# Moving the GNN weight loads to the Activation queue and preparing the edge-window offsets earlier

A Trainium2 kernel in raw Bass, reviewed for correctness before it was run.

## The reference

~~~python
import numpy as np
import jax
import jax.numpy as jnp
def _softmax(x, axis=-1):
    return jax.nn.softmax(x, axis=axis)
def _gelu(x):
    return jax.nn.gelu(x, approximate=True)
def _silu(x):
    return jax.nn.silu(x)
def _sigmoid(x):
    return jax.nn.sigmoid(x)
def _layernorm(x, axis=-1, eps=1e-05):
    m = jnp.mean(x, axis=axis, keepdims=True)
    v = jnp.var(x, axis=axis, keepdims=True)
    return (x - m) / jnp.sqrt(v + eps)
def _scatter_add(tgt, idx, src, axis=0):
    return tgt.at[idx].add(src)
def _segment_sum(src, seg, n):
    return jax.ops.segment_sum(src, seg, n)
kernel_name = 'mk_gnn_ffn_d1_gnn_r8_61d928'
def setup_inputs(seed: int=0):
    np.random.seed(seed)
    _w = jnp.asarray
    def _rec_inputs():
        import jax
        import jax.numpy as jnp
        _gk = jax.random.key(seed)
        x = -0.0003713 + 1 * jax.random.normal(jax.random.fold_in(_gk, 1), (6250, 256), jnp.float32)
        src = jax.random.randint(jax.random.fold_in(_gk, 2), (200000,), 0, 6250, jnp.int32)
        dst = jax.random.randint(jax.random.fold_in(_gk, 3), (200000,), 0, 6250, jnp.int32)
        _o = jnp.argsort(dst, stable=True)
        src = src[_o]
        dst = dst[_o]
        return (x, src, dst)
    x, src, dst = _rec_inputs()
    def _L0_gnn_setup():
        import jax, jax.numpy as jnp
        import numpy as np
        N_NODES = 6250
        N_EDGES = 200000
        IN_FEATS = 256
        HIDDEN = 512
        OUT_FEATS = 256
        EPS = 0.0
        key = jax.random.key(seed)
        ks = jax.random.split(key, 6)
        x = jax.random.normal(ks[0], (N_NODES, IN_FEATS), dtype=jnp.float32)
        edge_row = jax.random.randint(ks[1], (N_EDGES,), 0, N_NODES, dtype=jnp.int32)
        edge_col = jax.random.randint(ks[2], (N_EDGES,), 0, N_NODES, dtype=jnp.int32)
        W1 = jax.random.uniform(ks[3], (IN_FEATS, HIDDEN), dtype=jnp.float32, minval=-1.0 / np.sqrt(IN_FEATS), maxval=1.0 / np.sqrt(IN_FEATS))
        b1 = jnp.zeros((HIDDEN,), dtype=jnp.float32)
        W2 = jax.random.uniform(ks[4], (HIDDEN, OUT_FEATS), dtype=jnp.float32, minval=-1.0 / np.sqrt(HIDDEN), maxval=1.0 / np.sqrt(HIDDEN))
        b2 = jnp.zeros((OUT_FEATS,), dtype=jnp.float32)
        return {'x': x, 'edge_row': edge_row, 'edge_col': edge_col, 'W1': W1, 'b1': b1, 'W2': W2, 'b2': b2}
    _L0_gnn_all = _L0_gnn_setup()
    _L0_gnn_in = {k: v for k, v in _L0_gnn_all.items() if k in ('W1', 'b1', 'W2', 'b2')}
    del _L0_gnn_all
    def _L0_ffn_setup():
        import jax, jax.numpy as jnp
        import numpy as np
        B, S, H, F, E, K = (8, 512, 256, 512, 16, 2)
        EPS = 1e-05
        key = jax.random.key(seed)
        ks = jax.random.split(key, 9)
        sc = 0.02
        return {'x': jax.random.normal(ks[0], (B, S, H), dtype=jnp.float32), 'gate_w': jax.random.normal(ks[1], (H, E), dtype=jnp.float32) * sc, 'gate_b': jnp.zeros((E,), dtype=jnp.float32), 'w1': jax.random.normal(ks[2], (E, H, F), dtype=jnp.float32) * sc, 'b1': jnp.zeros((E, F), dtype=jnp.float32), 'w2': jax.random.normal(ks[3], (E, F, H), dtype=jnp.float32) * sc, 'b2': jnp.zeros((E, H), dtype=jnp.float32), 'gamma': jnp.ones((H,), dtype=jnp.float32), 'beta': jnp.zeros((H,), dtype=jnp.float32)}
    _L0_ffn_all = _L0_ffn_setup()
    _L0_ffn_in = {k: v for k, v in _L0_ffn_all.items() if k in ('gate_w', 'gate_b', 'w1', 'b1', 'w2', 'b2', 'gamma', 'beta')}
    del _L0_ffn_all
    return {'x': x, 'src': src, 'dst': dst, 'L0_gnn_W1': _L0_gnn_in['W1'], 'L0_gnn_b1': _L0_gnn_in['b1'], 'L0_gnn_W2': _L0_gnn_in['W2'], 'L0_gnn_b2': _L0_gnn_in['b2'], 'L0_ffn_gate_w': _L0_ffn_in['gate_w'], 'L0_ffn_gate_b': _L0_ffn_in['gate_b'], 'L0_ffn_w1': _L0_ffn_in['w1'], 'L0_ffn_b1': _L0_ffn_in['b1'], 'L0_ffn_w2': _L0_ffn_in['w2'], 'L0_ffn_b2': _L0_ffn_in['b2'], 'L0_ffn_gamma': _L0_ffn_in['gamma'], 'L0_ffn_beta': _L0_ffn_in['beta']}
def reference(x, src, dst, L0_gnn_W1, L0_gnn_b1, L0_gnn_W2, L0_gnn_b2, L0_ffn_gate_w, L0_ffn_gate_b, L0_ffn_w1, L0_ffn_b1, L0_ffn_w2, L0_ffn_b2, L0_ffn_gamma, L0_ffn_beta):
    import jax
    import jax.numpy as jnp
    def _L0_gnn_ref(x, edge_row, edge_col, W1, b1, W2, b2):
        import jax, jax.numpy as jnp
        import numpy as np
        N_NODES = 6250
        N_EDGES = 200000
        IN_FEATS = 256
        HIDDEN = 512
        OUT_FEATS = 256
        EPS = 0.0
        agg = jax.ops.segment_sum(x[edge_col], edge_row, num_segments=N_NODES)
        h = agg + (1.0 + EPS) * x
        h = h @ W1 + b1
        out = h @ W2 + b2
        return out
    def _L0_ffn_ref(x, gate_w, gate_b, w1, b1, w2, b2, gamma, beta):
        import jax, jax.numpy as jnp
        import numpy as np
        B, S, H, F, E, K = (8, 512, 256, 512, 16, 2)
        EPS = 1e-05
        gate_logits = x @ gate_w + gate_b
        topk_vals, topk_idx = jax.lax.top_k(gate_logits, K)
        topk_w = jax.nn.softmax(topk_vals, axis=-1)
        h = jax.nn.relu(jnp.einsum('bsh,ehf->bsef', x, w1) + b1)
        expert_out = jnp.einsum('bsef,efh->bseh', h, w2) + b2
        sel = jnp.take_along_axis(expert_out, topk_idx[:, :, :, None], axis=2)
        moe = jnp.sum(topk_w[..., None] * sel, axis=2)
        y = x + moe
        mu = jnp.mean(y, axis=-1, keepdims=True)
        var = jnp.var(y, axis=-1, keepdims=True)
        return (y - mu) / jnp.sqrt(var + EPS) * gamma + beta
    x = x + _L0_gnn_ref(_layernorm(x, axis=-1), src, dst, L0_gnn_W1, L0_gnn_b1, L0_gnn_W2, L0_gnn_b2)
    x = x + _L0_ffn_ref(_layernorm(x, axis=-1)[None], L0_ffn_gate_w, L0_ffn_gate_b, L0_ffn_w1, L0_ffn_b1, L0_ffn_w2, L0_ffn_b2, L0_ffn_gamma, L0_ffn_beta)[0]
    return x
_drawn_inputs = setup_inputs
def setup_inputs(seed=0):
    import zlib
    import numpy as np
    out = dict(_drawn_inputs(seed))
    spreads = {'L0_gnn_b1': (0.0, 0.283),
     'L0_gnn_b2': (0.0, 0.1),
     'L0_ffn_gate_b': (0.0, 0.364),
     'L0_ffn_b1': (0.0, 0.8),
     'L0_ffn_b2': (0.0, 0.343),
     'L0_ffn_gamma': (1.0, 0.2),
     'L0_ffn_beta': (0.0, 0.1)}
    factors = {'L0_ffn_w1': 2.882}
    for name, (base, spread) in spreads.items():
        noise = np.random.default_rng([zlib.crc32(name.encode()), seed]).standard_normal(out[name].shape)
        drawn = base * np.exp(spread * noise) if base else spread * noise
        out[name] = jnp.asarray(drawn.astype(out[name].dtype))
    for name, factor in factors.items():
        out[name] = (out[name] * factor).astype(out[name].dtype)
    return out
~~~

## The kernel before

This version passed the check below.

Parts that the change does not touch are left out, as marked.

~~~python
import concourse.bass as bass
from concourse import mybir
from contextlib import ExitStack
def prog(nc, x, src, dst, W1, b1, W2, b2, gate_w, gate_b, ew1, eb1, ew2, eb2, gamma, beta, out, list_d, off_d, slots_d, eo_d, xb_d, yn_d):
    fp32, fp16, i32 = mybir.dt.float32, mybir.dt.float16, mybir.dt.int32
    ALU, ACT, AX = mybir.AluOpType, mybir.ActivationFunctionType, mybir.AxisListType
    DS = bass.ds
    N, F = x.shape
    E = src.shape[0]
    HID = W1.shape[1]
    NP, NT = 125, 50
    BN = 314
    NS = -(-N // BN)
    NB = NS * NT
    EC = E // NP
    C = 2048
    LEVELS = 7
    BASE = 128
    SENTINEL = (NB + 50 + BASE) << 16
    K = 2
    WIN = 128 * K
    LAST_START = 128 * C - WIN
    HH, HL = 32, 32
    HP = 400
    PIECES = EC // HP
    UP = 2.0 ** 11
    GU = 10
    OR = 5
    AR = 2
    HJ = 4
    EPS = 1e-5
    X, EH = ew1.shape[0], ew1.shape[2]
    KT = 2 * NT
    NCH = (KT * NP + X * 127) // 128
    HA = EH // 128
    GR = 5
    FH = F // 128
    EARLY = 30
    LR = 4
    CU = 8
    kept, kept2 = [], []
    ctx = ExitStack()
    with ctx:
        def sb(name, shape, dt):
            return ctx.enter_context(nc.sbuf_tensor(name, shape, dt))
        def sem(name):
            return ctx.enter_context(nc.semaphore(name))
        XN, XS = 13056, NT * F
# ... lines 49 to 102 left out
        wf = sb("wf", [128, FH, F], fp32)
        w1s = keys[0][:, 0:FH * HID].rearrange("p (a n) -> p a n", a=FH)
        w2s = keys[1][:, 0:FH * HID].rearrange("p (a n) -> p a n", a=HID // 128)
        w1T = keys[0][:, FH * HID:2 * FH * HID].rearrange("p (a n) -> p a n", a=HID // 128)
        b1c = sb("b1c", [128, HID // 128], fp32)
        b2r = sb("b2r", [1, F], fp32)
        ones = sb("ones", [1, 128], fp32)
        cnt = sb("cnt", [HH, HL], fp32)
# ... lines 111 to 114 left out
        rnd = sb("rnd", [1, 8], i32)
        offrow = sb("offrow", [1, HH * HL], i32)
        yn = halves[0:NP, :, :].rearrange("p a n -> p (a n)").bitcast(fp32).rearrange("p (t f) -> p t f", t=NT)
        area = arena[:, 0:XN]
# ... lines 119 to 132 left out
        WN = FH * EH + HA * F
# ... lines 134 to 169 left out
        GB = (0, 1, 4, 5, 6)
# ... lines 171 to 176 left out
        ps = ctx.enter_context(nc.psum_tensor("ps", [128, 8, 512], fp32))
# ... lines 178 to 188 left out
        s_cnt, s_base, s_mx, s_mxT, s_rounds = sem("s_cnt"), sem("s_base"), sem("s_mx"), sem("s_mxT"), sem("s_rounds")
        s_offi, s_offd, s_offrow = sem("s_offi"), sem("s_offd"), sem("s_offrow")
        s_rows, s_signed, s_T, s_Tdone, s_R = sem("s_rows"), sem("s_signed"), sem("s_T"), sem("s_Tdone"), sem("s_R")
        s_Tup, s_Rup = sem("s_Tup"), sem("s_Rup")
        s_listed, s_list, s_out = sem("s_listed"), sem("s_list"), sem("s_out")
        s_x, s_diag, s_folded = sem("s_x"), sem("s_diag"), sem("s_folded")
        s_var, s_std, s_ln = sem("s_var"), sem("s_std"), sem("s_ln")
# ... lines 196 to 199 left out
        s_started = sem("s_started")
        s_round, s_offnew, s_tabs = sem("s_round"), sem("s_offnew"), sem("s_tabs")
        s_w, s_w1T, s_w1Te, s_wf, s_wfe = sem("s_w"), sem("s_w1T"), sem("s_w1Te"), sem("s_wf"), sem("s_wfe")
        s_hst, s_lin, s_x1 = sem("s_hst"), sem("s_lin"), sem("s_x1")
        s_zero, s_z, s_gw, s_gam, s_con2 = sem("s_zero"), sem("s_z"), sem("s_gw"), sem("s_gam"), sem("s_con2")
# ... lines 205 to 225 left out
        def over(t):
            return (XN + XS + (t + 1) * F - 1 - (XN + 2 * XS - X * WN)) // WN
        def later(lv):
            return range(EARLY + 4 * (lv - 1), min(EARLY + 4 * lv, NT))
        def experts(j, count, engine):
            _, values = nc.values_load_multi_w_load_instructions(
# ... lines 232 to 234 left out
        def _(pool):
# ... lines 236 to 256 left out
            with pool.Fori(0, NT - 1, 2) as t:
                for u in range(2):
                    low_half(t + u, u)
            pool.wait_ge(s_list, 32)
            nc.gpsimd.iota(firsts, pattern=[[512, NB]], base=512 * BASE, channel_multiplier=0,
                           allow_small_or_imprecise_dtypes=True).then_inc(s_firsts, 1)
# ... lines 263 to 287 left out
                    nc.gpsimd.indirect_dma_start(
                        out=slots_d, out_offset=bass.IndirectOffsetOnAxis(ap=posi[:, c:c + 1], axis=0),
                        in_=yn[:, t, :], in_offset=None).then_inc(s_scat[over(t)], 16)
            def store(j, u):
                pool.wait_ge(s_eo, j + 1 + LR)
                pool.dma_start(eo_d[DS(j * 128, 128), :], eo[:, u, :]).then_inc(s_store[u], 16)
            with pool.Fori(0, NCH - 2, 2) as j:
                for u in range(2):
                    store(j + u, u)
            store(NCH - 1, 0)
            pool.wait_ge(s_store[0], 16 * (NCH // 2 + 1))
            pool.wait_ge(s_store[1], 16 * (NCH // 2))
            for t in range(NT):
                if t >= 2 * GR:
                    pool.wait_ge(s_used, t - 2 * GR + 1)
                for k in range(2):
                    nc.gpsimd.indirect_dma_start(
                        out=got[t % (2 * GR)][:, k, :], out_offset=None, in_=eo_d,
                        in_offset=bass.IndirectOffsetOnAxis(ap=posi[:, k * NT + t:k * NT + t + 1], axis=0)
                        ).then_inc(s_got[t % (2 * GR)], 16)
        @block.sync
        def _(sp):
            sp.dma_start(dsts, dst.rearrange("(p j) -> p j", p=NP)).then_inc(s_dst, 16)
            sp.dma_start(srcs, src.rearrange("(p j) -> p j", p=NP)).then_inc(s_src, 16)
            sp.dma_start(x_sb[:, :, :], x.rearrange("(p t) f -> p t f", t=NT)).then_inc(s_x, 16)
            sp.dma_start(gw[:, :, :], gate_w.rearrange("(a p) e -> p a e", p=128)).then_inc(s_gw, 16)
            sp.dma_start(gb[:, :], gate_b.rearrange("(a n) -> a n", a=1).to_broadcast([NP, X])).then_inc(s_gw, 16)
            sp.wait_ge(s_z, 1)
            sp.dma_start(slots_d.rearrange("(j p) f -> p j f", p=128),
                         zeros[:, :].rearrange("p (a f) -> p a f", a=1).to_broadcast([128, NCH, F])).then_inc(s_zero, 16)
            sp.wait_ge(s_offi, 1)
            sp.dma_start(off_d.rearrange("(h l) -> h l", h=HH), offi[:, :]).then_inc(s_offd, 16)
            sp.wait_ge(s_offd, 16)
            sp.dma_start(offrow[:, :], off_d.rearrange("(a n) -> a n", a=1)).then_inc(s_offrow, 16)
            sp.wait_ge(s_offrow, 16)
            def weigh(w, e, lo):
                for a in range(2):
                    sp.wait_ge(s_sq, 2 * (lo + e) + a + 1)
                    sp.dma_start(sqs[a], w[DS(e, 1), a * w.shape[1] // 2:(a + 1) * w.shape[1] // 2, :].rearrange(
                        "e (p c) n -> p (e c n)", p=128)).then_inc(s_sqld[a], 16)
            sp.wait_ge(s_zero, 16)
            sp.wait_ge(s_hist, PIECES)
            with sp.Fori(0, X) as e:
                weigh(ew1, e, 0)
            with sp.Fori(0, X) as e:
                weigh(ew2, e, X)
            sp.wait_ge(s_sq, 4 * X + 1)
            sp.dma_start(sqs[0][:, 0:X * HA], eb1.rearrange("e (c n) -> (e c) n", c=128 // X)
                         ).then_inc(s_sqld[0], 16)
            for h in range(2):
                cols = slice(h * C // 2, (h + 1) * C // 2)
                sp.wait_ge(s_listed, 2 * h + 2)
                sp.dma_start(list_d.rearrange("(p c) w -> p c w", p=128)[:, cols, :], listed[:, cols, :]).then_inc(s_list, 16)
            sp.wait_ge(s_list, 32)
            sp.dma_start(w1s, W1.rearrange("(a p) n -> p a n", p=128)).then_inc(s_w, 16)
            sp.dma_start(w2s, W2.rearrange("(a p) n -> p a n", p=128)).then_inc(s_w, 16)
            with nc.allow_non_contiguous_dma(reason="512 numbers, once"):
                sp.dma_start(b1c[:, :], b1.rearrange("(a p) -> p a", p=128)).then_inc(s_w, 16)
            sp.dma_start(b2r[:, :], b2.rearrange("(a n) -> a n", a=1)).then_inc(s_w, 16)
            sp.wait_ge(s_rounds, 1)
            rounds = sp.value_load(rnd[0:1, 4:5], min_val=1, max_val=E // WIN + 1)
            with sp.Fori(0, rounds) as r:
                sp.wait_ge(s_offnew, r + 1)
                sp.sem_inc(s_started, 1)
                with sp.Fori(0, NB // GU // 2) as g:
                    _, starts = nc.values_load_multi_w_load_instructions(
                        offrow[0:1, DS(g * 2 * GU, 2 * GU)], engines=[mybir.EngineType.SP], min_val=0, max_val=LAST_START)
                    for v in range(2 * GU):
                        sp.wait_ge(s_oh, r * NB + g * 2 * GU + v + 1)
                        sp.dma_start(win[:, v % GU, :, :].rearrange("p k w -> p (k w)"),
                                     list_d[DS(starts[v], WIN), :].rearrange("(p k) w -> p (k w)", p=128)
                                     ).then_inc(s_win[v % GU], 16)
                sp.drain().then_inc(s_round, 1)
            sp.wait_ge(s_hst, NT)
            sp.dma_start(gam[:, :], gamma.rearrange("(a n) -> a n", a=1).to_broadcast([NP, F])).then_inc(s_gam, 16)
            sp.dma_start(bet[:, :], beta.rearrange("(a n) -> a n", a=1).to_broadcast([NP, F])).then_inc(s_gam, 16)
            sp.dma_start(b1r, eb1.rearrange("e (a n) -> (e a) n", a=HA)).then_inc(s_b1r, 16)
            sp.wait_ge(s_yn, NT)
            sp.dma_start(yn_d.rearrange("(p t) f -> p t f", t=NT), yn).then_inc(s_parked, 16)
            sp.wait_ge(s_xb, NT)
            sp.dma_start(xb_d.rearrange("(p t) f -> p t f", t=NT), x_sb).then_inc(s_parked, 16)
            sp.wait_ge(s_erow, 1)
            sp.wait_ge(s_scales, 1)
            sp.wait_ge(s_yn, NT)
            def stage_weights(e, u):
                sp.wait_ge(s_wlo, e + 1)
                sp.dma_start(staged[u][:, 0:FH * EH].rearrange("p (a n) -> p a n", a=FH),
                             ew1[DS(e, 1), :, :].rearrange("e (a p) n -> p (e a) n", p=128)).then_inc(s_stg[u], 16)
                sp.dma_start(staged[u][:, FH * EH:].rearrange("p (a n) -> p a n", a=HA),
                             ew2[DS(e, 1), :, :].rearrange("e (a p) n -> p (e a) n", p=128)).then_inc(s_stg[u], 16)
            stage_weights(0, 0)
            stage_weights(1, 1)
            sp.wait_ge(s_parked, 32)
            with sp.Fori(2, 8 - 1, 2) as e:
                for u in range(2):
                    stage_weights(e + u, u)
            for e in range(8, X):
                tiles = sum(over(t) == e for t in range(NT))
                if tiles:
                    sp.wait_ge(s_scat[e], 16 * 2 * tiles)
                stage_weights(e, e % 2)
            def load(j, u):
                sp.wait_ge(s_ct, j + 1)
                sp.dma_start(xr[:, u, :], slots_d[DS(j * 128, 128), :]).then_inc(s_xld[u], 16)
            with sp.Fori(0, NCH - LR, LR) as j:
                for u in range(LR):
                    load(j + u, u)
            load(NCH - 1, 0)
            sp.wait_ge(s_ffn, NCH + 2)
            def reload(g, h):
                cols = DS(g * GR, GR)
                sp.dma_start(yn[:, cols, :], yn_d.rearrange("(p t) f -> p t f", t=NT)[:, cols, :]).then_inc(s_back[h], 16)
                sp.dma_start(x_sb[:, cols, :], xb_d.rearrange("(p t) f -> p t f", t=NT)[:, cols, :]).then_inc(s_back[h], 16)
            def put(g):
                sp.wait_ge(s_fin, g + 1)
                cols = DS(g * GR, GR)
                sp.dma_start(out.rearrange("(p t) f -> p t f", t=NT)[:, cols, :], yn[:, cols, :]).then_inc(s_out, 16)
            reload(0, 0)
            reload(1, 1)
            with sp.Fori(1, NT // GR // 2) as g:
                for h in range(2):
# ... lines 409 to 415 left out
        def _(dve):
            V = nc.vector
# ... lines 418 to 429 left out
            dve.wait_ge(s_const, 10)
            for lv in range(LEVELS + 1):
                link(V.tensor_scalar(bit[:, :], rown[:, :], lv, 1, ALU.logical_shift_right, ALU.bitwise_and))
                link(V.tensor_scalar(sign[:, lv:lv + 1], bit[:, :], -2.0, 1.0, ALU.mult, ALU.add))
            link(V.tensor_tensor(toggle[:, 1:], sign[:, 0:LEVELS], sign[:, 1:], ALU.mult))
            def split(whole, quotient, rest, t1):
# ... lines 436 to 505 left out
            def exchange(source, sz, k, both, other=None):
                join()
                target = keys[1 - state[0]]
                if both:
                    i, o = (a.rearrange("p (m d q w k) -> p m d q w k", d=2, q=sz // (2 * k), w=2, k=k)
                            for a in (source, target[:, :]))
                    for d in range(2):
                        a, b = i[:, :, d, :, 0, :], i[:, :, d, :, 1, :]
                        after(V.tensor_tensor(o[:, :, d, :, 0, :], a, b, ALU.max if d else ALU.min))
                        after(V.tensor_tensor(o[:, :, d, :, 1, :], a, b, ALU.min if d else ALU.max))
                else:
                    i, o = (a.rearrange("p (q w k) -> p q w k", w=2, k=k) for a in (source, target[:, :]))
                    a, b = i[:, :, 0, :], i[:, :, 1, :]
                    if other is not None:
                        b = other.rearrange("p (q k) -> p q k", k=k)
                    after(V.tensor_tensor(o[:, :, 0, :], a, b, ALU.min))
                    after(V.tensor_tensor(o[:, :, 1, :], a, b, ALU.max))
                state[0] = 1 - state[0]
            def now():
                return keys[state[0]][:, :]
            def halves_exchange(k, s_done, source=None, other=None, ready=None, finished=None):
                H = C // 2
                begin = state[0]
                for h in range(2):
                    if ready:
                        ready(h)
                    at, dist = begin, k
                    while dist:
                        join()
                        ps_in = dist == k and source is not None
                        i = (source if ps_in else keys[at])[:, h * H:(h + 1) * H].rearrange("p (q w k) -> p q w k", w=2, k=dist)
                        o = keys[1 - at][:, h * H:(h + 1) * H].rearrange("p (q w k) -> p q w k", w=2, k=dist)
                        a, b = i[:, :, 0, :], i[:, :, 1, :]
                        if ps_in:
                            b = other[:, h * H // 2:(h + 1) * H // 2].rearrange("p (q k) -> p q k", k=dist)
                        after(V.tensor_tensor(o[:, :, 0, :], a, b, ALU.min))
                        after(V.tensor_tensor(o[:, :, 1, :], a, b, ALU.max))
                        at, dist = 1 - at, dist // 2
                    join()
                    if finished:
                        finished(h, keys[at], keys[1 - at])
                    else:
                        V.tensor_copy(bit[0:1, :], rown[0:1, :]).then_inc(s_done, 1)
                state[0] = at
            def list_half(h, a, b):
                cols = slice(h * C // 2, (h + 1) * C // 2)
                dve.wait_ge(s_sq, 4 * X + 3)
                link(V.tensor_scalar(b[:, cols].bitcast(i32), a[:, cols].bitcast(i32), 7, None, ALU.logical_shift_right))
                V.tensor_copy(listed[:, cols, 0], b[:, cols].bitcast(i32)).then_inc(s_listed, 1)
                link(V.tensor_scalar(a[:, cols].bitcast(i32), a[:, cols].bitcast(i32), 127, None, ALU.bitwise_and))
                V.tensor_copy(listed[:, cols, 1], a[:, cols].bitcast(i32)).then_inc(s_listed, 1)
            sz = 2
            while sz < C:
                k = sz // 2
                while k:
                    exchange(now(), sz, k, True)
                    k //= 2
                if sz == 16:
                    digits_hot(2)
                elif sz == 32:
                    dve.wait_ge(s_x, 16)
                    with dve.Fori(0, NT - 9, 10) as t:
                        for u in range(10):
                            statistics(t + u, s_ln)
                    moments(s_ln, s_std, s_var, UP)
                elif sz == 64:
                    digits_hot(3)
                    factors(s_ln, s_std, UP)
                elif sz == 256:
                    offsets()
                sz *= 2
            exchange(now(), C, C // 2, False)
            halves_exchange(C // 4, s_rows)
            for lv in range(1, LEVELS + 1):
                kept.append(state[0])
                def turned(h):
                    dve.wait_ge(s_T, 4 * (lv - 1) + 2 * h + 2)
                    dve.wait_ge(s_Tup, 4 * (lv - 1) + 2 * h + 2)
                halves_exchange(2 ** (lv - 1), s_Tdone, psT, upper, turned)
                kept2.append(state[0])
                dve.wait_ge(s_R, 4 * lv)
                dve.wait_ge(s_Rup, 2 * lv)
                exchange(psR, C, C // 2, False, upper)
                halves_exchange(C // 4, s_rows, finished=list_half if lv == LEVELS else None)
            dve.wait_ge(s_lnE, NT)
            link(V.memset(xnT[:, :, N:], 0.0))
            dve.wait_ge(s_offrow, 16)
            V.tensor_scalar(offrow[:, :], offrow[:, :], LAST_START, None, ALU.min).then_inc(s_offnew, 1)
            dve.wait_ge(s_rounds, 1)
            rounds = dve.value_load(rnd[0:1, 4:5], min_val=1, max_val=E // WIN + 1)
            dve.sem_inc(s_oh, GU)
            dve.wait_ge(s_list, 32)
            dve.wait_ge(s_firsts, 1)
            def onehots(r, S, G):
                g = S * (NT // GU) + G
                for u in range(GU):
                    dve.wait_ge(s_win[u], (r * (NB // GU) + g) * 16 + 16)
                    dve.wait_ge(s_built, r * NB + g * GU + u + 1)
                    for k in range(K):
                        V.tensor_scalar(ohd[:, u % OR, k, :], places[:, 0:128], win[:, u, k, 1:2], None, ALU.is_equal)
                    for k in range(K):
                        last = V.tensor_scalar(ohs[:, u % OR, k, :], places[:, :], firsts[:, DS(g * GU + u, 1)],
                                               win[:, u, k, 0:1], ALU.add, ALU.is_equal)
                    last.then_inc(s_oh, 1)
            def block_sums(r, S, bank):
                dve.wait_ge(s_main, r * NB + S * NT + NT + AR)
                V.scalar_tensor_tensor(xnT[:, :, DS(S * BN, BN)], ps[:, bank:bank + 2, 0:BN], 1.0 / UP,
                                       xnT[:, :, DS(S * BN, BN)], ALU.mult, ALU.add).then_inc(s_agg, 1)
            def block_after(r, S, bank):
                onehots(r, S, 0)
                block_sums(r, S - 1, bank)
                with dve.Fori(1, NT // GU) as G:
                    onehots(r, S, G)
            with dve.Fori(0, rounds) as r:
                with dve.Fori(0, NT // GU) as G:
                    onehots(r, 0, G)
                with dve.Fori(1, NS - 2, 2) as S:
                    block_after(r, S, 2)
                    block_after(r, S + 1, 4)
                block_after(r, NS - 1, 2)
                block_sums(r, NS - 1, 4)
                dve.wait_ge(s_round, r + 1)
                V.tensor_scalar(offrow[:, :], offrow[:, :], WIN, LAST_START, ALU.add, ALU.min).then_inc(s_offnew, 1)
            dve.wait_ge(s_w1T, 1)
            for a in range(HID // 128):
                last = V.tensor_copy(w1T[:, a, :], ps[:, 4 + a // 2, (a % 2) * 256:(a % 2) * 256 + 256])
            last.then_inc(s_w1Te, 1)
            dve.wait_ge(s_wf, 1)
            V.tensor_copy(wf[:, :, :], ps[:, 6, :].rearrange("p (a f) -> p a f", a=FH)).then_inc(s_wfe, 1)
            V.tensor_copy(biasb, ps[0:NP, 7, 0:F]).then_inc(s_bias, 1)
            def residual(t, u, first=False):
                dve.wait_ge(s_lin, t + 1)
                dve.wait_ge(s_pre, t + 1)
                if not first:
                    dve.wait_ge(s_x1, t)
                V.tensor_tensor(x_sb[:, DS(t, 1), :].rearrange("p a f -> p (a f)"), ps[0:NP, u, 0:F],
                                x_sb[:, DS(t, 1), :].rearrange("p a f -> p (a f)"), ALU.add).then_inc(s_x1, 1)
                if not first:
                    statistics(t - 1, s_ln2)
            residual(0, 0, True)
            residual(1, 1)
# ... lines 647 to 673 left out
            for k in range(2):
# ... lines 675 to 677 left out
                link(V.scalar_tensor_tensor(one, one, -64.0, over_tiles(eix64[:, :], NT), ALU.mult, ALU.add))
                link(V.tensor_reduce(which[:, k, :], one, AX.X, ALU.min))
                link(V.tensor_tensor(one, over_tiles(eix[:, :], NT), over_experts(which[:, k, :]), ALU.is_equal))
                if k == 0:
# ... lines 682 to 714 left out
            link(V.tensor_reduce(erowf[:, :], reach, AX.X, ALU.add))
            V.tensor_scalar(erow[:, :], erowf[:, :], X - 1, None, ALU.min).then_inc(s_erow, 1)
            dve.wait_ge(s_root, 1)
            link(V.scalar_tensor_tensor(bound[:, 2:3], bound[:, 0:1], 16.5, bound[:, 2:3], ALU.mult, ALU.add))
# ... lines 719 to 822 left out
            finish(NT // GR - 1)
        @block.scalar
        def _(act):
            A = nc.scalar
            act.sem_inc(s_sq, 2)
            act.wait_ge(s_var, 1)
            act.wait_ge(s_const, 10)
            A.activation(var[:, :], var[:, :], ACT.Sqrt, bias=eps[0:NP, :], scale=1.0 / F).then_inc(s_std, 1)
            act.wait_ge(s_ln, NT + 1)
            act.wait_ge(s_hist, PIECES)
            def normalise(t, u, first=False):
                if not first:
                    act.wait_ge(s_lnT, t - 1)
                    act.wait_ge(s_lo, t - 1)
                A.activation(xs[:, u, :], x_sb[:, DS(t, 1), :].rearrange("p a f -> p (a f)"), ACT.Identity,
                             bias=shift[:, DS(t, 1)], scale=rstd[:, DS(t, 1)]).then_inc(s_xs, 1)
                act.wait_ge(s_xs, t + 1)
                A.activation(xh[:, DS(t, 1), :].rearrange("p a f -> p (a f)"), xs[:, u, :], ACT.Copy).then_inc(s_hi, 1)
                act.wait_ge(s_lnT, t + 1)
                A.activation(xnT[:, :, DS(t * NP, NP)], ps[:, u, 0:FH * NP].rearrange("p (a n) -> p a n", a=FH),
                             ACT.Copy, scale=1.0 / UP).then_inc(s_lnE, 1)
            for t in range(2):
                normalise(t, t, True)
            with act.Fori(2, EARLY - 1, 2) as t:
                for u in range(2):
                    normalise(t + u, u)
            for lv in range(1, LEVELS + 1):
                a, b = keys[kept[lv - 1]], keys[1 - kept[lv - 1]]
                k = 2 ** (lv - 1)
                for h in range(2):
                    act.wait_ge(s_rows, 2 * (lv - 1) + h + 1)
                    for q in range(2 * h, 2 * h + 2):
                        nc.scalar.activation(b[:, q * 512:(q + 1) * 512], a[:, q * 512:(q + 1) * 512], ACT.Copy,
                                             scale=toggle[:, lv:lv + 1]).then_inc(s_signed, 1)
                    for q in range(2 * h, 2 * h + 2):
                        act.wait_ge(s_T, 4 * (lv - 1) + q + 1)
                        nc.scalar.activation(upper[:, q * 256:(q + 1) * 256].rearrange("p (a k) -> p a k", k=k),
                                             ps[:, q, :].rearrange("p (a w k) -> p a w k", w=2, k=k)[:, :, 1, :],
                                             ACT.Copy).then_inc(s_Tup, 1)
                for q in range(2):
                    act.wait_ge(s_R, 4 * (lv - 1) + q + 3)
                    nc.scalar.activation(upper[:, q * 512:(q + 1) * 512], ps[:, 6 + q, :], ACT.Copy).then_inc(s_Rup, 1)
                for t in later(lv):
                    normalise(t, t % 2)
                first, last, base = [(0, 4, 0), (4, 8, 0), (8, 12, 0), (12, 16, 0), (0, 6, X), (6, 11, X), (11, 16, X)][lv - 1]
                with act.Fori(first, last) as e:
                    for a in range(2):
                        act.wait_ge(s_sqld[a], 16 * (e + base) + 16)
                        A.activation(sqs[a], sqs[a], ACT.Square, accum_out=squares[:, DS(2 * (e + base) + a, 1)]).then_inc(s_sq, 1)
            act.wait_ge(s_sqld[0], 16 * (2 * X + 1))
            A.activation(sqs[0][:, 0:X * HA], sqs[0][:, 0:X * HA], ACT.Square, accum_out=squares[:, 4 * X:]).then_inc(s_sq, 1)
            act.wait_ge(s_rounds, 1)
            rounds = act.value_load(rnd[0:1, 4:5], min_val=1, max_val=E // WIN + 1)
            act.sem_inc(s_at, AR)
            with act.Fori(0, rounds) as r:
                with act.Fori(0, NB // GU) as g:
                    n0 = (r * (NB // GU) + g) * GU
                    for u in range(GU):
                        act.wait_ge(s_built, n0 + u + 1 + OR)
                        act.wait_ge(s_main, n0 + u + 1)
                        A.activation(atn[:, u % AR, :], ps[0:NP, u % AR, 0:BN], ACT.Copy).then_inc(s_at, 1)
            act.wait_ge(s_agg, rounds * NS + 2)
            def stage(t, u, first=False):
                if not first:
                    act.wait_ge(s_lin, t - 1)
                A.activation(hst[:, u, :, :], xnT[:, :, DS(t * NP, NP)], ACT.Copy).then_inc(s_hst, 1)
            for t in range(2):
                stage(t, t, True)
            with act.Fori(2, NT - 1, 2) as t:
                for u in range(2):
                    stage(t + u, u)
            act.wait_ge(s_var2, 1)
            A.activation(var[:, :], var[:, :], ACT.Sqrt, bias=eps[0:NP, :], scale=1.0 / F).then_inc(s_std2, 1)
            act.wait_ge(s_ln2, NT + 1)
            with act.Fori(0, NT) as t:
                A.activation(yn[:, DS(t, 1), :].rearrange("p a f -> p (a f)"), x_sb[:, DS(t, 1), :].rearrange("p a f -> p (a f)"),
                             ACT.Identity, bias=shift[:, DS(t, 1)], scale=rstd[:, DS(t, 1)]).then_inc(s_yn, 1)
            act.wait_ge(s_gap, 1)
            A.activation(share[:, 1, :], share[:, 1, :], ACT.Exp).then_inc(s_exp, 1)
            act.wait_ge(s_sum, 1)
            A.activation(bound[:, 0:3], ps[:, 1, 0:3], ACT.Sqrt).then_inc(s_root, 1)
            act.wait_ge(s_scales, 1)
            def high(e, u, pair):
                act.wait_ge(s_stg[u], pair * 32 + 32)
                for m, (a, b) in enumerate(((0, FH * EH), (FH * EH, WN))):
                    A.activation(wts[:, DS(e, 1), 0, a:b].rearrange("p e n -> p (e n)"), staged[u][:, a:b], ACT.Copy,
                                 scale=up2[:, m:m + 1]).then_inc(s_whi, 1)
            with act.Fori(0, X // 2) as g:
                for u in range(2):
                    high(g * 2 + u, u, g)
            def hidden(j, u, e):
                act.wait_ge(s_eo, j + 1)
                act.dma_start(wb2[:, u % LR, :], eb2[DS(e, 1), :].to_broadcast([128, F])).then_inc(s_wb[u % LR], 16)
                act.wait_ge(s_ffn, j + 1)
                for m in range(2):
                    act.wait_ge(s_l1, j * HA + 2 * m + 2 + 2 * HA)
                    act.wait_ge(s_hl, 2 * j + m + 1)
                    for a in range(2 * m, 2 * m + 2):
                        A.activation(hs[:, u % 2, a * 128:(a + 1) * 128], ps[:, 2 + 4 * (u % 2) + m, (a % 2) * 128:(a % 2 + 1) * 128],
                                     ACT.Relu, bias=b1T[:, DS(e * HA + a, 1)], scale=back[:, 0:1]).then_inc(s_hs, 1)
                    part = slice(m * EH // 2, (m + 1) * EH // 2)
                    act.wait_ge(s_hs, 4 * j + 2 * m + 2)
                    A.activation(hT[:, u % 2, 0, part], hs[:, u % 2, part], ACT.Copy).then_inc(s_hh, 1)
            with act.Fori(0, NCH - CU, CU) as j:
                es = experts(j, CU, mybir.EngineType.Activation)
                for u in range(CU):
                    hidden(j + u, u, es[u])
# ... lines 930 to 938 left out
        def _(pe):
            T = nc.tensor
            HG = 10
# ... lines 942 to 972 left out
            with pe.Fori(2, EARLY - 1, 2) as t:
                for u in range(2):
                    turn(t + u, u)
            for lv in range(1, LEVELS + 1):
                b = keys[1 - kept[lv - 1]]
                pe.wait_ge(s_lnE, EARLY + sum(len(later(i)) for i in range(1, lv)))
                for q in range(16):
                    if q % 4 == 0:
                        pe.wait_ge(s_signed, 4 * (lv - 1) + q // 4 + 1)
                    t = T.transpose(psT[:, q * 128:(q + 1) * 128], b[:, q * 128:(q + 1) * 128], ident[:, :])
                    if q % 4 == 3:
                        t.then_inc(s_T, 1)
                b = keys[kept2[lv - 1]]
                for q in range(16):
                    if q % 8 == 0:
                        pe.wait_ge(s_Tdone, 2 * (lv - 1) + q // 8 + 1)
                    t = T.transpose(psR[:, q * 128:(q + 1) * 128], b[:, q * 128:(q + 1) * 128], ident[:, :])
                    if q % 4 == 3:
                        t.then_inc(s_R, 1)
                for t in later(lv):
                    turn(t, t % 2)
            pe.wait_ge(s_Tdone, 2 * LEVELS)
# ... lines 995 to 1032 left out
            pe.wait_ge(s_agg, rounds * NS + 2)
            pe.wait_ge(s_w, 64)
            for a in range(HID // 128):
                for f in range(FH):
                    last = T.transpose(ps[:, 4 + a // 2, (a % 2) * 256 + f * 128:(a % 2) * 256 + (f + 1) * 128],
                                       w1s[:, f, a * 128:(a + 1) * 128], ident[:, :])
            last.then_inc(s_w1T, 1)
            pe.wait_ge(s_w1Te, 1)
            for f in range(FH):
                for a in range(HID // 128):
                    T.matmul(ps[:, 6, f * F:(f + 1) * F], w1T[:, a, f * 128:(f + 1) * 128], w2s[:, a, :],
                             start=a == 0, stop=a == HID // 128 - 1)
            for a in range(HID // 128):
                T.matmul(ps[0:NP, 7, 0:F], b1c[:, a:a + 1].to_broadcast([128, NP]), w2s[:, a, :], start=a == 0, stop=False)
            last = T.matmul(ps[0:NP, 7, 0:F], ones[0:1, 0:NP], b2r[:, :], start=False, stop=True)
            last.then_inc(s_wf, 1)
            pe.wait_ge(s_wfe, 1)
# ... lines 1050 to 1100 left out
            PARTS = ((0, 0), (0, 1), (1, 0))
# ... lines 1102 to 1137 left out
_INS = ['x', 'src', 'dst', 'L0_gnn_W1', 'L0_gnn_b1', 'L0_gnn_W2', 'L0_gnn_b2', 'L0_ffn_gate_w', 'L0_ffn_gate_b',
        'L0_ffn_w1', 'L0_ffn_b1', 'L0_ffn_w2', 'L0_ffn_b2', 'L0_ffn_gamma', 'L0_ffn_beta']
_OUTS = [((6250, 256), 'float32')]
def kernel(**inputs):
# ... lines 1142 to 1147 left out
    for name in _INS:
        a = _np.ascontiguousarray(inputs[name])
        arrays[f"in_{name}_dram"] = a
        args.append(nc.dram_tensor(f"in_{name}_dram", a.shape, _mybir.dt.from_np(a.dtype), kind="ExternalInput").ap())
    for i, (shape, dtype) in enumerate(_OUTS):
        dt = _mybir.dt.from_np(_np.dtype(dtype))
        outs.append(nc.dram_tensor(f"out_{i}_dram", shape, dt, kind="ExternalOutput").ap())
    list_d = nc.dram_tensor("list_d", (262144, 2), _mybir.dt.float32, kind="Internal").ap()
    off_d = nc.dram_tensor("off_d", (1024,), _mybir.dt.int32, kind="Internal").ap()
    slots_d = nc.dram_tensor("slots_d", (113 * 128, 256), _mybir.dt.float32, kind="Internal").ap()
    eo_d = nc.dram_tensor("eo_d", (113 * 128, 256), _mybir.dt.float32, kind="Internal").ap()
    xb_d = nc.dram_tensor("xb_d", (6250, 256), _mybir.dt.float32, kind="Internal").ap()
    yn_d = nc.dram_tensor("yn_d", (6250, 256), _mybir.dt.float32, kind="Internal").ap()
# ... lines 1161 to 1164 left out
~~~

## The change

The change shortens the path between the end of the edge sort and the first edge window. The loads of W1, W2, b1 and b2 leave the SP queue and are issued by the Activation engine once the sorted list has been stored. The first clamp of `offrow` moves from after the sort into its second merge level. SP can then enter the round loop and load the first window starts while the list is still being written, and it waits for `s_list` only before issuing the window loads.

~~~diff
--- before.py
+++ after.py
@@ -337,22 +337,17 @@
             for h in range(2):
                 cols = slice(h * C // 2, (h + 1) * C // 2)
                 sp.wait_ge(s_listed, 2 * h + 2)
                 sp.dma_start(list_d.rearrange("(p c) w -> p c w", p=128)[:, cols, :], listed[:, cols, :]).then_inc(s_list, 16)
-            sp.wait_ge(s_list, 32)
-            sp.dma_start(w1s, W1.rearrange("(a p) n -> p a n", p=128)).then_inc(s_w, 16)
-            sp.dma_start(w2s, W2.rearrange("(a p) n -> p a n", p=128)).then_inc(s_w, 16)
-            with nc.allow_non_contiguous_dma(reason="512 numbers, once"):
-                sp.dma_start(b1c[:, :], b1.rearrange("(a p) -> p a", p=128)).then_inc(s_w, 16)
-            sp.dma_start(b2r[:, :], b2.rearrange("(a n) -> a n", a=1)).then_inc(s_w, 16)
             sp.wait_ge(s_rounds, 1)
             rounds = sp.value_load(rnd[0:1, 4:5], min_val=1, max_val=E // WIN + 1)
             with sp.Fori(0, rounds) as r:
                 sp.wait_ge(s_offnew, r + 1)
                 sp.sem_inc(s_started, 1)
                 with sp.Fori(0, NB // GU // 2) as g:
                     _, starts = nc.values_load_multi_w_load_instructions(
                         offrow[0:1, DS(g * 2 * GU, 2 * GU)], engines=[mybir.EngineType.SP], min_val=0, max_val=LAST_START)
+                    sp.wait_ge(s_list, 32)
                     for v in range(2 * GU):
                         sp.wait_ge(s_oh, r * NB + g * 2 * GU + v + 1)
                         sp.dma_start(win[:, v % GU, :, :].rearrange("p k w -> p (k w)"),
                                      list_d[DS(starts[v], WIN), :].rearrange("(p k) w -> p (k w)", p=128)
@@ -577,8 +572,11 @@
             exchange(now(), C, C // 2, False)
             halves_exchange(C // 4, s_rows)
             for lv in range(1, LEVELS + 1):
                 kept.append(state[0])
+                if lv == 2:
+                    dve.wait_ge(s_offrow, 16)
+                    V.tensor_scalar(offrow[:, :], offrow[:, :], LAST_START, None, ALU.min).then_inc(s_offnew, 1)
                 def turned(h):
                     dve.wait_ge(s_T, 4 * (lv - 1) + 2 * h + 2)
                     dve.wait_ge(s_Tup, 4 * (lv - 1) + 2 * h + 2)
                 halves_exchange(2 ** (lv - 1), s_Tdone, psT, upper, turned)
@@ -588,10 +586,8 @@
                 exchange(psR, C, C // 2, False, upper)
                 halves_exchange(C // 4, s_rows, finished=list_half if lv == LEVELS else None)
             dve.wait_ge(s_lnE, NT)
             link(V.memset(xnT[:, :, N:], 0.0))
-            dve.wait_ge(s_offrow, 16)
-            V.tensor_scalar(offrow[:, :], offrow[:, :], LAST_START, None, ALU.min).then_inc(s_offnew, 1)
             dve.wait_ge(s_rounds, 1)
             rounds = dve.value_load(rnd[0:1, 4:5], min_val=1, max_val=E // WIN + 1)
             dve.sem_inc(s_oh, GU)
             dve.wait_ge(s_list, 32)
@@ -872,8 +868,14 @@
             act.wait_ge(s_sqld[0], 16 * (2 * X + 1))
             A.activation(sqs[0][:, 0:X * HA], sqs[0][:, 0:X * HA], ACT.Square, accum_out=squares[:, 4 * X:]).then_inc(s_sq, 1)
             act.wait_ge(s_rounds, 1)
             rounds = act.value_load(rnd[0:1, 4:5], min_val=1, max_val=E // WIN + 1)
+            act.wait_ge(s_list, 32)
+            act.dma_start(w1s, W1.rearrange("(a p) n -> p a n", p=128)).then_inc(s_w, 16)
+            act.dma_start(w2s, W2.rearrange("(a p) n -> p a n", p=128)).then_inc(s_w, 16)
+            with nc.allow_non_contiguous_dma(reason="512 numbers, once"):
+                act.dma_start(b1c[:, :], b1.rearrange("(a p) -> p a", p=128)).then_inc(s_w, 16)
+            act.dma_start(b2r[:, :], b2.rearrange("(a n) -> a n", a=1)).then_inc(s_w, 16)
             act.sem_inc(s_at, AR)
             with act.Fori(0, rounds) as r:
                 with act.Fori(0, NB // GU) as g:
                     n0 = (r * (NB // GU) + g) * GU
~~~

## The check

The check is the build for the chip, then a run in the instruction-level simulator with its race detector on. The run must end, and the outputs must be finite and agree with the reference within bounds. The ways it can end:

A. it passes
B. a data race: two accesses to the same memory (SBUF, PSUM or DRAM) that nothing orders, a PSUM bank conflict among them
C. a semaphore race: a wait that different increments can meet, or an increment or clear that is not ordered with a wait and can change what the wait sees
D. deadlock or hang: instructions wait on each other for ever, whether the build finds the cycle, the simulator stops, or the run times out
E. NaN or inf turns up in an output or on the way
F. wrong values: finite, but they differ from the reference by more than the check allows
G. a read of memory that was never written or still holds another tile's data, or an access out of bounds
H. the build refuses the kernel: no space, an operand or instruction that the hardware rules do not allow, or a check of the builder such as low-precision accumulation
I. the chip stops the program with an error

## The review, before the run

**`offrow`.** The writers are SP's DMA and the two DVE clamps; the reader is SP's `values_load_multi_w_load_instructions`. The moved clamp keeps `dve.wait_ge(s_offrow, 16)`, so it follows the DMA. SP reads only after `sp.wait_ge(s_offnew, r + 1)`. The clamp at the end of a round waits `s_round`, which SP raises from its drain after all 50 groups of 20 starts. `s_offnew` counts 1 from level 2 and then one per round, so round r finds r+1 exactly as before. No shown line reads the unclamped row in between. LAST_START is 261888, exact in fp32.

**Deadlock from the earlier wait.** DVE now needs `s_offrow` at level 2. SP issues that load after `s_z` and `s_offi`, and `offsets()` runs at `sz == 256`, before level 1. DVE's level 2 already depended on it. It needs `s_Tup` from ACT's level 2, which follows ACT's level-1 squares, which need `s_sqld` from `weigh`, and SP runs `weigh` after `sp.wait_ge(s_offrow, 16)`. No new cycle appears.

**ACT waiting on `s_list`.** The 32 comes from two list DMAs, which need `s_listed` 2 and 4. `list_half` needs `s_sq >= 4*X+3`. ACT supplies that count (2 + 64 + 1 = 67) before it reaches the new wait. Neither SP nor DVE needs ACT's main loop in order to finish the list.

**`w1s` and `w2s` over `keys`.** The last DVE accesses to `keys` are in `list_half`. `s_listed == 4` follows them, SP waits for it before the second list DMA, and ACT waits for that DMA. PE's transposes and ACT's sign copies from the same buffers reach DVE through `s_T`, `s_R`, `s_Tup` and `s_Rup`. The ordering equals the old one on SP. PE still takes `pe.wait_ge(s_w, 64)`, and four DMAs of 16 give 64. `b1c` and `b2r` are buffers of their own. ACT already issues DMAs (`wb2`), and the Trainium skill's page on DMA bandwidth and descriptors puts SP and Activation on the same hardware descriptor path.

**`list_d` and `win`.** Window loads come after `sp.wait_ge(s_list, 32)`, which stands before the `v` loop in every group. The semaphore never falls, so repeating the wait is harmless. Each load also needs `s_oh`. The first GU credits come from `dve.sem_inc(s_oh, GU)`, after the list halves, `s_lnE` and the linked memset. A sequencer increment alone would not prove that earlier engine work had finished. The `link` on the memset appears to wait for its completion, and the list copies are ordered through `s_listed` as well. Slot reuse through `s_win` and `s_oh` is unchanged.

**`s_started` deserves the least trust.** SP raises it earlier now, and no wait on it is shown. SP still reaches it only after `s_listed` 4. DVE has then passed every sort read of PSUM, and ACT has passed every normalise, because `s_sq` 4X+3 follows them in ACT's stream. Only two facts are lost: completion of the list DMAs and of the memset of `xnT[:, :, N:]`. Pool waits `s_list` itself before `firsts`. The shown uses of those tail columns are DVE's own, and PE's window work needs one-hots made after both.

**Same-engine order on DVE.** The inserted op bypasses `link` and `after`, but it touches only `offrow`. The preceding `halves_exchange` has joined, and the next one joins again. The later clamp is ordered through `s_offnew`, SP and `s_round`.

**Build and numerics.** Shapes, dtypes and access patterns are the same as before. The non-contiguous allowance moved along with the `b1c` load. No arithmetic changes.

Chances: A 90%, B 4%, C 1%, D 2%, E 0.5%, F 1%, G 0.5%, H 0.5%, I 0.5%.

Forecast: A

## The result

The version passed the check.

## Which parts matter

Each of these was run through the same check:

- the change without its part at lines 341 to 346 (from `sp.wait_ge(s_list, 32)`) of the kernel before: failed with a data race ("RaceCondition: Single-core race (core 0) / WRITE(keys0) without proper synchronization with prior op WRITE(keys0) that updates s_w to 16, but this WRITE only waited on s_w >= 0. Both are SDMA packets (numbered per (queue, engine) ring, over the whole run, in the order their producers registered them): prior is packets on HWDGE queue of SP (qSPDynamicHW) engines 0,1,2,3,4,5,6,7,8,9,10,11,12,13,14,15 (#75 on engine 0); current is packets on HWDGE queue of Activation (qActDynamicHW) engines 0,1,2,3,4,5,6,7,8,9,10,11,12,13,14,15 (#0 on engine 0): different D")
- the change without its part at lines 581 to 581 (from `def turned(h):`) of the kernel before: deadlocked ("DeadlockException: Deadlock detected! / simulate(): machine quiescent with 5 timeline(s) still parked — deadlock: /   core 0 I-120: parked on SemWait { wait: SyncWait { sync_type: semaphore, id: 145, ant_name: Some("s_bias"), wait_mode: sem_ge_imm, wait_value: Some(1), wait_reg: None }, receive_overhead_ns: 8 }")
- the change without its part at lines 876 to 876 (from `act.sem_inc(s_at, AR)`) of the kernel before: deadlocked ("DeadlockException: Deadlock detected! / simulate(): machine quiescent with 46 timeline(s) still parked — deadlock: /   core 0 I-120: parked on SemWait { wait: SyncWait { sync_type: semaphore, id: 145, ant_name: Some("s_bias"), wait_mode: sem_ge_imm, wait_value: Some(1), wait_reg: None }, receive_overhead_ns: 8 }")

## Why

The change moves work between queues, and it holds because each moved piece kept exactly one copy and one ordering wait. The three part-removal runs bear on the copies: two on the weight loads and one on the clamp. No run removed an ordering wait alone.

**The weight loads.** `w1s` lies in `keys[0]` and `w2s` in `keys[1]`, the sort buffers. SP used to issue their loads after `sp.wait_ge(s_list, 32)`; ACT now issues them after `act.wait_ge(s_list, 32)`. That count needs both list stores. The second store waits for `s_listed` 4, which DVE reaches only after the last copy in `list_half`, so the sort is finished with the buffers.

The old loads had to go. With SP's copies left in, the run failed with a data race on `keys0`. A write on the Activation ring met a write on the SP ring that updates `s_w` to 16, and the later write "only waited on s_w >= 0". Sharing `s_list` orders the loads after the sort, but not one queue's load against the other's.

The new loads had to arrive too. With both sets absent, `s_w` has no increment among the lines shown, and `pe.wait_ge(s_w, 64)` cannot pass. In code order that wait stands before PE raises `s_w1T`. DVE waits for `s_w1T` before it reaches the copy that raises `s_bias`. The run stopped as a deadlock with a waiter parked on `s_bias`, which is downstream of that missing load. As written, four DMAs of 16 give 64.

**The first clamp of `offrow`.** SP's round 0 begins with `sp.wait_ge(s_offnew, r + 1)`, so it needs one increment, and its window loads follow. DVE's `onehots` waits for `s_win` from those loads. DVE's end-of-round clamp, the only other increment shown, comes after the one-hots and after `dve.wait_ge(s_round, r + 1)`. With the moved clamp left out, SP waits for DVE at the round's start and DVE waits for SP inside the round. That run deadlocked, again with the report naming `s_bias`.

Keeping the old clamp as well would have put `s_offnew` one ahead. SP could then start the next round before its `offrow` update. Not run.

**The window loads and `list_d`.** SP can now enter the round loop before the list store has landed. `sp.wait_ge(s_list, 32)` ahead of the `v` loop is what holds the window loads back. `s_oh` cannot replace it, because `dve.sem_inc(s_oh, GU)` stands before `dve.wait_ge(s_list, 32)`. SP and the stores share a queue, but the Trainium skill's page on DMA bandwidth and descriptors says that two DMAs on one queue are not ordered and that the completion semaphore must be awaited. A version without this wait was not run.

**No new cycle.** `list_half` needs `s_sq` at 4·16+3 = 67. ACT supplies 2 + 64 + 1 = 67 before it reaches its new wait on `s_list`. DVE's level-2 wait on `s_offrow` is met by SP before SP begins the expert loads that ACT's level 1 needs.

**Not settled.** No wait on `s_started`, which is raised earlier now, is among the lines shown. The passing run with the race detector covers the earlier increment only for the inputs simulated. No run shows whether the change saves time.

## On a chip

No chip run is shown, so both the result and any time saved there remain open. The Trainium skill's page on DMA bandwidth and descriptors says that DMAs issued from SP and Activation run on the same 16 engines and interleave, so moving the loads to ACT can save issue time on SP but does not add bandwidth.

## The review in hindsight

The forecast of A was right. Two counts decided it. One was "four DMAs of 16 give 64" against `pe.wait_ge(s_w, 64)`. The other was "`s_offnew` counts 1 from level 2 and then one per round". The runs that leave out the ACT loads or the moved clamp deadlock, as a shortfall in these counts would make them, though the reports name `s_bias`. The step that traced `w1s` and `w2s` back through `s_list` and `s_listed` to `list_half` closed the other main risk.

One point was left loose. The review sets the `s_oh` credits beside the `s_list` wait as a further condition on window loads, without noting that `dve.sem_inc(s_oh, GU)` comes before DVE's own `dve.wait_ge(s_list, 32)`. The first GU credits are therefore not ordered after the completed list store, and for the loads they admit SP's new wait carries `list_d` alone. The conclusion does not change. Naming `s_started` as the weakest place was fair: no wait on it is among the lines shown, and the passing run did not contradict the argument.

## What to carry to other kernels

When a load or an update moves to another queue or an earlier place, check that exactly one copy remains. Here a duplicate load raced across two rings, while a missing load and a missing clamp each starved a semaphore count. Carry over the wait that guarded the old position, place it before the access that needs it, since sharing a queue does not order a DMA's read after an earlier DMA's write of the same bytes, and check what else the earlier waits on the old queue had guaranteed. In a deadlock report, follow the named wait back to the missing increment: both deadlocks here named `s_bias`, though the missing increments were of `s_w` and `s_offnew`.
